# A change to a kernel

A Trainium2 kernel in Tile. Each change is traced through the code before it is run; then its result is given, and at the end why.

## The inputs

From the reference program:

~~~python
kernel_name = 'mk_seq_preln_d2_jaxref_r4_9f7fee'
~~~

The reference program's inputs, by name, type and shape:

~~~text
L0_attn_inputs: float32 [8, 1024, 256]
L0_attn_attn_mask: bool [256, 256]
L0_attn_Wq: float32 [256, 256]
L0_attn_bq: float32 [256]
L0_attn_Wk: float32 [256, 256]
L0_attn_bk: float32 [256]
L0_attn_Wv: float32 [256, 256]
L0_attn_bv: float32 [256]
L0_attn_Wo: float32 [256, 256]
L0_attn_bo: float32 [256]
L0_attn_ln1_g: float32 [256]
L0_attn_ln1_b: float32 [256]
L0_attn_W1: float32 [256, 1024]
L0_attn_b1: float32 [1024]
L0_attn_W2: float32 [1024, 256]
L0_attn_b2: float32 [256]
L0_attn_ln2_g: float32 [256]
L0_attn_ln2_b: float32 [256]
L0_ffn_w1: float32 [256, 1024]
L0_ffn_b1: float32 [1024]
L0_ffn_w2: float32 [1024, 256]
L0_ffn_b2: float32 [256]
L1_attn_W_qkv: float32 [768, 256]
L1_attn_b_qkv: float32 [768]
L1_ffn_w_gate: float32 [704, 256]
L1_ffn_w_up: float32 [704, 256]
L1_ffn_w_down: float32 [256, 704]
~~~

## The kernel

This version passes the check below.

~~~python
from contextlib import ExitStack
import concourse.bass as bass
import concourse.tile as tile
from concourse import mybir
from concourse._compat import with_exitstack
from concourse.masks import make_block_diagonal, make_identity, make_upper_triangular
F32 = mybir.dt.float32
I32 = mybir.dt.int32
BF16 = mybir.dt.bfloat16
AF = mybir.ActivationFunctionType
ALU = mybir.AluOpType
AX = mybir.AxisListType
P = 128
D = 256
H = 16
DH = D // H
FF = 1024
NF = FF // P
INTER = 704
V_PADS = 6
W_FF = 5
QB = 16
G = 4
GT = G * P
LN_EPS = 1e-5
ATT_EPS = 1e-6
INTER_TILES = [(t * P, min(P, INTER - t * P)) for t in range((INTER + P - 1) // P)]
@with_exitstack
def block_stack_kernel(ctx: ExitStack, tc: tile.TileContext, a: dict, out: bass.AP):
    nc = tc.nc
    x_dram = a["L0_attn_inputs"]
    B, L, _ = x_dram.shape
    NCH = L // P
    NG = NCH // G
    const = ctx.enter_context(tc.tile_pool(name="const", bufs=1))
    big = ctx.enter_context(tc.tile_pool(name="big", bufs=1))
    wk = ctx.enter_context(tc.tile_pool(name="wk", bufs=2))
    sm = ctx.enter_context(tc.tile_pool(name="sm", bufs=4))
    hbm = ctx.enter_context(tc.tile_pool(name="hbm", bufs=1, space=bass.MemoryType.DRAM))
    ps = ctx.enter_context(tc.tile_pool(name="ps", bufs=6, space=bass.MemoryType.PSUM))
    pt = ctx.enter_context(tc.tile_pool(name="pt", bufs=2, space=bass.MemoryType.PSUM))
    def mm_bank():
        bank = ps.tile([P, 512], F32, tag="mm", name="mm")
        return bank
    def t256(name):
        t = wk.tile([P, D], F32, tag="t256", name=name, bufs=9)
        return t
    def t512(name):
        t = wk.tile([P, 512], F32, tag="t512", name=name, bufs=13)
        return t
    def t704(name):
        t = wk.tile([P, INTER], F32, tag="t704", name=name, bufs=3)
        return t
    def kept(shape, name, bufs):
        t = big.tile(shape, F32, tag=name, name=name, bufs=bufs)
        return t
    def small(shape, name, bufs=4):
        t = sm.tile(shape, F32, tag=name, name=name, bufs=bufs)
        return t
    def load_row(name, width):
        t = const.tile([P, width], F32, tag=f"b_{name}", name=f"b_{name}")
        nc.sync.dma_start(out=t, in_=a[name].partition_broadcast(P))
        return t
    def load_tiles(name, width, kt):
        t = const.tile([P, kt, width], F32, tag=f"w_{name}", name=f"w_{name}")
        nc.sync.dma_start(out=t, in_=a[name].rearrange("(k p) n -> p k n", p=P))
        return t
    def load_cols(name, n):
        t = const.tile([P, n], F32, tag=f"c_{name}", name=f"c_{name}")
        nc.sync.dma_start(out=t, in_=a[name])
        return t
    ident = const.tile([P, P], F32, name="ident")
    make_identity(nc, ident)
    triu = const.tile([P, P], F32, name="triu")
    make_upper_triangular(nc, triu)
    bdiag = const.tile([P, P], F32, name="bdiag")
    make_block_diagonal(nc, bdiag, DH)
    parity = const.tile([P, 2], F32, name="parity")
    nc.vector.tensor_reduce(
        parity, bdiag.rearrange("p (g e d) -> p e g d", e=2, d=DH), AX.XY, ALU.max
    )
    neghalf = const.tile([P, 1], F32, name="neghalf")
    nc.vector.memset(neghalf, -0.5)
    one = const.tile([P, 1], F32, name="one")
    nc.vector.memset(one, 1.0)
    hsum = const.tile([P, 4, 32], F32, name="hsum")
    nc.vector.memset(hsum, 0.0)
    for b in range(4):
        nc.vector.tensor_copy(
            hsum[:, b, 8 * b : 8 * b + 8], bdiag.rearrange("p (h d) -> p h d", d=DH)[:, :, 0]
        )
    pos_i = const.tile([P, P], I32, name="pos_i")
    for t in range(G):
        nc.gpsimd.iota(
            pos_i[32 * t : 32 * t + 32, :], pattern=[[1, P]], base=t * P + 1, channel_multiplier=0
        )
    pos = const.tile([P, P], F32, name="pos")
    nc.vector.tensor_copy(pos, pos_i)
    rpos = const.tile([P, NG, P], F32, name="rpos")
    for g in range(NG):
        nc.vector.tensor_scalar(rpos[:, g, :], pos, float(g * GT), None, ALU.add)
    nc.vector.reciprocal(rpos, rpos)
    row_i = const.tile([P, 1], I32, name="row_i")
    nc.gpsimd.iota(row_i, pattern=[[0, 1]], base=0, channel_multiplier=1)
    nc.vector.tensor_scalar(row_i, row_i, 16, None, ALU.bitwise_and)
    src = const.tile([P, 1], F32, name="src")
    nc.vector.tensor_copy(src, row_i)
    nc.vector.tensor_scalar(src, src, 1.0 / 16.0, None, ALU.mult)
    sink = const.tile([P, 1], F32, name="sink")
    nc.vector.tensor_scalar(sink, src, -1.0, 1.0, ALU.mult, ALU.add)
    sign = const.tile([P, 1], F32, name="sign")
    nc.vector.tensor_scalar(sign, src, 2.0, -1.0, ALU.mult, ALU.add)
    upper = const.tile([P, 1], F32, name="upper")
    nc.vector.tensor_scalar(upper, sink, 3e38, 1.0, ALU.mult, ALU.add)
    lower = const.tile([P, 1], F32, name="lower")
    nc.vector.tensor_scalar(lower, upper, -1.0, None, ALU.mult)
    same = const.tile([P, G, 32], F32, name="same")
    nc.vector.tensor_reduce(
        same[:, 0, :], ident.rearrange("p (t r) -> p r t", r=32), AX.X, ALU.add
    )
    front = const.tile([P, G, 32], F32, name="front")
    nc.vector.memset(front, 0.0)
    for t in range(1, G):
        nc.vector.tensor_copy(same[:, t, :], same[:, 0, :])
        nc.vector.tensor_copy(front[: 32 * t, t, :], same[: 32 * t, 0, :])
    v_pads = []
    for i in range(V_PADS):
        v = const.tile([P, H, 32], F32, name=f"v_pad{i}")
        nc.gpsimd.memset(v, 0.0)
        v_pads.append(v)
    def load_x(s, g):
        xg = kept([P, G, D], "xg", 2)
        nc.sync.dma_start(
            out=xg,
            in_=x_dram[s, g * GT : (g + 1) * GT, :].rearrange("(c p) d -> p c d", p=P),
        )
        return xg
    x_next = load_x(0, 0)
    wqkv = const.tile([P, 2, 3 * D], F32, name="wqkv")
    bqk1 = const.tile([P, 4], F32, name="bqk1")
    for i, n in enumerate("qkv"):
        nc.sync.dma_start(
            out=wqkv[:, :, i * D : (i + 1) * D],
            in_=a[f"L0_attn_W{n}"].rearrange("(k p) n -> p k n", p=P),
        )
        if n != "v":
            nc.sync.dma_start(
                out=bqk1[:, 2 * i : 2 * i + 2],
                in_=a[f"L0_attn_b{n}"].rearrange("(k p) -> p k", p=P),
            )
    bv1 = load_row("L0_attn_bv", D)
    wo = load_tiles("L0_attn_Wo", D, 2)
    bo = load_row("L0_attn_bo", D)
    ln1g, ln1b = load_row("L0_attn_ln1_g", D), load_row("L0_attn_ln1_b", D)
    b1 = load_cols("L0_attn_b1", NF)
    b2 = load_row("L0_attn_b2", D)
    ln2g, ln2b = load_row("L0_attn_ln2_g", D), load_row("L0_attn_ln2_b", D)
    fb1 = load_cols("L0_ffn_b1", NF)
    fb2 = load_row("L0_ffn_b2", D)
    wv3 = const.tile([P, 2, D], F32, name="wv3")
    nc.sync.dma_start(
        out=wv3, in_=a["L1_attn_W_qkv"][:, 2 * D :].rearrange("(k p) n -> p k n", p=P)
    )
    bsm = load_cols("L1_attn_b_qk", 4)
    bsv = load_row("L1_attn_b_v", D)
    wqk = const.tile([P, 2, D], F32, name="wqk")
    bqk = const.tile([P, 2], F32, name="bqk")
    wgT = const.tile([P, 2, INTER], F32, name="wgT")
    wuT = const.tile([P, 2, INTER], F32, name="wuT")
    wdT = const.tile([P, len(INTER_TILES), D], F32, name="wdT")
    def ln_stats(src):
        st = small([P, 6], "ln_st")
        nc.vector.bn_stats(st, src)
        mv = small([P, 2], "ln_mv")
        nc.vector.bn_aggr(mv, st)
        ve = small([P, 1], "ln_ve")
        nc.gpsimd.tensor_scalar(ve, mv[:, 1:2], LN_EPS, 1.0, ALU.add, ALU.mult)
        rstd = small([P, 1], "ln_rstd")
        nc.gpsimd.tensor_tensor(rstd, ve, neghalf, ALU.pow)
        return mv[:, 0:1], rstd
    def layernorm(dst, src):
        mean, rstd = ln_stats(src)
        nc.vector.tensor_scalar(dst, src, mean, rstd, ALU.subtract, ALU.mult)
    def layernorm_affine(dst, src, gain, shift):
        mean, rstd = ln_stats(src)
        nc.vector.scalar_tensor_tensor(src, src, mean, gain, ALU.subtract, ALU.mult)
        nc.vector.scalar_tensor_tensor(dst, src, rstd, shift, ALU.mult, ALU.add)
    def transposed(dst, srcs, copy):
        bank = pt.tile([P, 4, P], F32, tag="tr", name="tr")
        for i, src in enumerate(srcs):
            nc.tensor.transpose(bank[:, i, :], src, ident)
        copy(dst, bank[:, : len(srcs), :])
    def halves(t):
        return [t[:, 0:P], t[:, P : 2 * P]]
    def two(t):
        return t.rearrange("p (k t) -> p k t", k=2)
    def ffn(inT, wa, ba, func, wb, finish):
        acc = None
        before = None
        for f in range(NF + 1):
            hidden = None
            if f < NF:
                w = big.tile([P, 2 * D], F32, tag="w_ff", name="w_ff", bufs=W_FF)
                cols = slice(f * P, (f + 1) * P)
                nc.sync.dma_start(
                    out=two(w[:, :D]), in_=a[wa][:, cols].rearrange("(k p) n -> p k n", p=P)
                )
                nc.sync.dma_start(out=w[:, D:], in_=a[wb][cols, :])
                bank = mm_bank()
                for k in range(2):
                    nc.tensor.matmul(
                        bank,
                        lhsT=w[:, k * P : (k + 1) * P],
                        rhs=inT[:, k, :],
                        start=k == 0,
                        stop=k == 1,
                    )
                hidden = t512("hidden"), w
                nc.scalar.activation(hidden[0], bank, func, bias=ba[:, f : f + 1])
            if before is not None:
                h, w = before
                acc = acc or [mm_bank(), mm_bank()]
                for c in range(G):
                    half = c % 2
                    nc.tensor.matmul(
                        acc[c // 2][:, half * D : (half + 1) * D],
                        lhsT=h[:, c * P : (c + 1) * P],
                        rhs=w[:, D:],
                        start=f == 1 and half == 0,
                        stop=f == NF,
                        skip_group_check=True,
                    )
            before = hidden
            yield
        for c in range(G):
            half = c % 2
            finish(c, acc[c // 2][:, half * D : (half + 1) * D])
            yield
    def blocks(t, width):
        return t[:, :width].rearrange("p (b e) -> p b e", e=QB)
    def wide(v, rows, nb):
        return v.unsqueeze(2).to_broadcast([rows, nb, QB])
    def fp4_exact(src, dst, rows, width, temp):
        nb = width // QB
        src, dst = src[:rows, :width], dst[:rows, :width]
        amax = small([P, D // QB], "q_amax", 2)[:rows, :nb]
        nc.vector.tensor_reduce(
            amax, blocks(src, width), AX.X, ALU.max, apply_absolute_value=True
        )
        s = small([P, D // QB], "q_s", 2)[:rows, :nb]
        r = small([P, D // QB], "q_r", 2)[:rows, :nb]
        nc.vector.tensor_scalar(s, amax, 1.0 / 6.0, None, ALU.mult)
        nc.vector.scalar_tensor_tensor(r, s, -4.0, amax, ALU.mult, ALU.add)
        nc.vector.scalar_tensor_tensor(r, s, -2.0, r, ALU.mult, ALU.add)
        nc.vector.scalar_tensor_tensor(s, r, 1.0 / 6.0, s, ALU.mult, ALU.add)
        nc.vector.tensor_scalar(s, s, 1e-12, None, ALU.max)
        mag = temp("q_mag")[:rows, :width]
        nc.scalar.activation(mag, src, AF.Abs)
        nc.scalar.activation(src, src, AF.Sign)
        lo = temp("q_lo")[:rows, :width]
        hi = temp("q_hi")[:rows, :width]
        over = temp("q_over")[:rows, :width]
        def above(dst_, mid):
            nc.vector.scalar_tensor_tensor(
                blocks(dst_, width), wide(s, rows, nb), mid, blocks(mag, width), ALU.mult, ALU.is_lt
            )
        def add_above(acc, mid):
            above(over, mid)
            nc.vector.tensor_tensor(acc, acc, over, ALU.add)
        above(hi, 5.0)
        nc.vector.tensor_scalar(hi, hi, 2.0, None, ALU.mult)
        above(lo, 0.25)
        for mid in (3.5, 2.5):
            add_above(hi, mid)
        for mid in (0.75, 1.25, 1.75):
            add_above(lo, mid)
        nc.vector.scalar_tensor_tensor(lo, hi, 2.0, lo, ALU.mult, ALU.add)
        nc.vector.tensor_scalar(s, s, 0.5, None, ALU.mult)
        nc.vector.tensor_tensor(blocks(lo, width), blocks(lo, width), wide(s, rows, nb), ALU.mult)
        nc.gpsimd.tensor_tensor(dst, lo, src, ALU.mult)
    def fp4(src, width):
        nb = width // QB
        src = src[:, :width]
        amax = small([P, INTER // QB], "x_amax", 2)[:, :nb]
        nc.vector.tensor_reduce(
            amax, blocks(src, width), AX.X, ALU.max, apply_absolute_value=True
        )
        sc = small([P, INTER // QB], "x_s", 2)[:, :nb]
        nc.vector.tensor_scalar(sc, amax, 1.0 / 6.0, 1e-12, ALU.mult, ALU.max)
        rc = small([P, INTER // QB], "x_r", 2)[:, :nb]
        nc.vector.reciprocal(rc, sc)
        nc.vector.scalar_tensor_tensor(
            blocks(src, width), blocks(src, width), 1.0 - 2.0**-23, wide(rc, P, nb), ALU.mult, ALU.mult
        )
        c = wk.tile([P, INTER], BF16, tag="q_c", name="q_c", bufs=2)[:, :width]
        nc.scalar.activation(c, src, AF.Square, scale=(2.0**22 / 6.0) ** 0.5)
        nc.vector.tensor_scalar(c, c, 2.0**22 * 4.0 / 3.0, None, ALU.add)
        nc.vector.tensor_tensor(src, src, c, ALU.add)
        nc.vector.tensor_tensor(src, src, c, ALU.subtract)
        nc.vector.tensor_tensor(blocks(src, width), blocks(src, width), wide(sc, P, nb), ALU.mult)
    def fp4_weights():
        pieces = []
        for name, dstT in (("L1_ffn_w_gate", wgT), ("L1_ffn_w_up", wuT)):
            for r0, rows in INTER_TILES:
                raw = t256("w_raw")
                nc.sync.dma_start(out=raw[:rows, :], in_=a[name][r0 : r0 + rows, :])
                quant = t256("w_quant")
                fp4_exact(raw, quant, rows, D, t256)
                pieces.append(
                    [
                        (dstT[:, k, r0 : r0 + rows], quant[:rows, k * P : (k + 1) * P])
                        for k in range(2)
                    ]
                )
                yield from turn_weights(pieces, 1)
        for n in range(2):
            for c0 in range(0, INTER, D):
                width = min(D, INTER - c0)
                raw = t256("w_raw")
                nc.sync.dma_start(
                    out=raw[:, :width],
                    in_=a["L1_ffn_w_down"][n * P : (n + 1) * P, c0 : c0 + width],
                )
                quant = t256("w_quant")
                fp4_exact(raw, quant, P, width, t256)
                piece = []
                for f0 in range(0, width, P):
                    rows = min(P, width - f0)
                    dst = wdT[:rows, (c0 + f0) // P, n * P : (n + 1) * P]
                    piece.append((dst, quant[:, f0 : f0 + rows]))
                pieces.append(piece)
                yield from turn_weights(pieces, 1)
        yield from turn_weights(pieces, 0)
    def turn_weights(pieces, left):
        while len(pieces) > left:
            bank = pt.tile([P, 4, P], F32, tag="tr", name="tr")
            for k, (dst, src) in enumerate(pieces.pop(0)):
                rows, cols = src.shape
                nc.tensor.transpose(bank[:cols, k, :rows], src, ident[:rows, :rows])
                nc.scalar.copy(dst, bank[:cols, k, :rows])
        yield
    def softmax_weights():
        turned = []
        for i in range(2):
            raw = two(t512("wqk_raw"))
            nc.sync.dma_start(
                out=raw,
                in_=a["L1_attn_W_qkv"][:, i * D : (i + 1) * D].rearrange("(k p) n -> p k n", p=P),
            )
            t = two(t512("wqk_T"))
            for f in range(2):
                transposed(
                    t[:, f, :].rearrange("p (k t) -> p k t", k=2),
                    [raw[:, k, f * P : (f + 1) * P] for k in range(2)],
                    nc.scalar.copy,
                )
            turned.append(t)
        for e in range(2):
            bank = mm_bank()
            for f in range(2):
                nc.tensor.matmul(
                    bank[:, :D],
                    lhsT=turned[0][:, f, e * P : (e + 1) * P],
                    rhs=turned[1][:, f, :],
                    start=f == 0,
                    stop=f == 1,
                )
            nc.scalar.mul(wqk[:, e, :], bank[:, :D], 1.0 / 16.0)
            bank = mm_bank()
            for f in range(2):
                nc.tensor.matmul(
                    bank[:, 0:1],
                    lhsT=turned[1][:, f, e * P : (e + 1) * P],
                    rhs=bsm[:, f : f + 1],
                    start=f == 0,
                    stop=f == 1,
                )
            nc.scalar.mul(bqk[:, e : e + 1], bank[:, 0:1], 1.0 / 16.0)
    def v_columns(v, pairs):
        return bass.AP(
            tensor=v.tensor,
            offset=v.offset + 64 * pairs.start,
            ap=[list(v.ap[0]), [64, len(pairs)], [64 - DH, 2], [1, DH]],
        )
    def staggered(stages, n):
        for step in range(n + len(stages) - 1):
            for k in range(len(stages) - 1, -1, -1):
                if 0 <= step - k < n:
                    stages[k](step - k)
                    yield
    weight_pieces = fp4_weights()
    def head_sums(prods):
        bank = mm_bank()[:, :P]
        for b, prod in enumerate(prods):
            for t in range(G):
                nc.tensor.matmul(
                    bank[32 * t : 32 * t + 32, :],
                    lhsT=hsum[:, b, :],
                    rhs=prod[:, t * P : (t + 1) * P],
                    start=b == 0,
                    stop=b == 3,
                    skip_group_check=True,
                )
        return bank
    def spread(packed, tiles):
        flat = hbm.tile([32, GT], F32, tag="packed", name="packed", bufs=4)
        nc.sync.dma_start(out=flat.rearrange("r (t l) -> t r l", l=P), in_=packed)
        out = {}
        for b in tiles:
            t = out[b] = t512("spread")
            nc.sync.dma_start(
                out=t,
                in_=bass.AP(
                    tensor=flat.tensor,
                    offset=flat.offset + 8 * b * GT,
                    ap=[[GT, 8], [0, DH], [1, GT]],
                ),
            )
        return out
    def running(out, cur, carry, b, first, last):
        nc.vector.tensor_tensor_scan(
            out,
            one.to_broadcast([P, GT]),
            cur,
            ATT_EPS if first else carry[:, b : b + 1],
            ALU.mult,
            ALU.add,
        )
        if not last:
            nc.vector.tensor_copy(carry[:, b : b + 1], out[:, GT - 1 :])
    next_pad = 0
    def linear_attention(s, g, past, res, hT):
        nonlocal x_next, next_pad
        xg = x_next
        if (s, g) != (B - 1, NG - 1):
            x_next = load_x(s + (g + 1) // NG, (g + 1) % NG)
        first, last = g == 0, g == NG - 1
        if first:
            past["cur"] = small([P, 4], "carry_cur", 2)
            past["w"] = small([P, 4], "carry_w", 2)
        n0T = two(kept([P, 2 * GT], "inT", 3))
        vs = []
        for i in range(G):
            n0 = t256("n0")
            layernorm(n0, xg[:, i, :])
            here = slice(i * P, (i + 1) * P)
            transposed(n0T[:, :, here], halves(n0), nc.scalar.copy)
            rc = kept([P, D], "res", 16)
            nc.gpsimd.tensor_tensor(rc, n0, bo, ALU.add)
            res.append(rc)
            bank = mm_bank()
            for k in range(2):
                nc.tensor.matmul(
                    bank[:, :D],
                    lhsT=n0T[:, k, here],
                    rhs=wqkv[:, k, 2 * D :],
                    start=k == 0,
                    stop=k == 1,
                )
            v = t256("v")
            nc.vector.tensor_tensor(v, bank[:, :D], bv1, ALU.add)
            vs.append(v)
            yield
        cur = []
        for b in range(4):
            bank = mm_bank()
            for k in range(2):
                nc.tensor.matmul(
                    bank,
                    lhsT=wqkv[:, k, b * P : (b + 1) * P],
                    rhs=n0T[:, k, :],
                    start=k == 0,
                    stop=k == 1,
                )
            t = kept([P, GT], "qk", 6)
            nc.scalar.activation(t, bank, AF.Sigmoid, bias=bqk1[:, b : b + 1])
            cur.append(t)
            yield
        prods = [None] * 4
        for b in (2, 0, 3, 1):
            other = (b + 2) % 4
            prods[other] = t512("prod")
            running(prods[other], cur[b], past["cur"], b, first, last)
            nc.vector.scalar_tensor_tensor(
                prods[other], cur[other], ATT_EPS, prods[other], ALU.add, ALU.mult
            )
            yield
        bank = head_sums(prods)
        r1 = small([P, P], "r1", 2)
        nc.vector.reciprocal(r1, bank)
        flow = small([P, P], "flow", 2)
        nc.vector.scalar_tensor_tensor(flow, pos, float(g * GT), r1, ALU.add, ALU.mult)
        weighted = spread(flow, (2, 0, 3, 1))
        yield
        for b in (2, 0, 3, 1):
            other = (b + 2) % 4
            w = weighted[b]
            nc.vector.tensor_tensor(w, cur[b], w, ALU.mult)
            prods[other] = t512("prod")
            running(prods[other], w, past["w"], b, first, last)
            nc.vector.scalar_tensor_tensor(
                prods[other], cur[other], ATT_EPS, prods[other], ALU.add, ALU.mult
            )
            yield
        bank = head_sums(prods)
        e = small([P, P], "e", 2)
        nc.vector.tensor_tensor(e, bank, rpos[:, g, :], ALU.mult)
        nc.vector.tensor_scalar(e, e, upper, lower, ALU.min, ALU.max)
        total = small([P, 1], "total", 2)
        nc.scalar.activation(e, e, AF.Exp, scale=sign, accum_out=total)
        yield
        bank = mm_bank()[:, 0:1]
        nc.tensor.matmul(
            bank, lhsT=front.rearrange("p t r -> p (t r)"), rhs=total, start=True, stop=first
        )
        if not first:
            nc.tensor.matmul(
                bank,
                lhsT=same.rearrange("p t r -> p (t r)"),
                rhs=past["total"],
                start=False,
                stop=True,
            )
        if not last:
            if not first:
                nc.vector.tensor_tensor(total, total, past["total"], ALU.add)
            past["total"] = total
        ahead = small([P, 1], "ahead", 2)
        nc.scalar.copy(ahead, bank)
        div = small([P, P], "div", 2)
        nc.vector.tensor_tensor_scan(div, src.to_broadcast([P, P]), e, ahead, ALU.mult, ALU.add)
        nc.vector.tensor_scalar(div, div, sink, None, ALU.add)
        nc.vector.reciprocal(div, div)
        nc.vector.scalar_tensor_tensor(e, pos, float(g * GT), e, ALU.add, ALU.mult)
        nc.vector.tensor_scalar(e, e, src, None, ALU.mult)
        nc.vector.scalar_tensor_tensor(e, r1, sink, e, ALU.mult, ALU.add)
        scale = small([P, P], "scale", 2)
        nc.vector.tensor_tensor(scale, e, div, ALU.mult)
        wide_scale = spread(scale, (0, 1))
        bank = pt.tile([P, 4, P], F32, tag="tr", name="tr")
        nc.tensor.transpose(bank[:, 0, :], scale, ident)
        comp = small([P, G, 32], "comp", 2)
        nc.scalar.copy(comp, bank[:, 0, :].rearrange("p (t r) -> p t r", r=32))
        yield
        pads = []
        for i in range(G):
            pad = v_pads[(next_pad + i) % V_PADS]
            nc.vector.tensor_tensor(
                v_columns(pad, range(H // 2)),
                vs[i].rearrange("p (j e d) -> p j e d", e=2, d=DH),
                comp[:, i, H:].rearrange("p (j e) -> p j e", e=2).unsqueeze(3)
                .to_broadcast([P, H // 2, 2, DH]),
                ALU.mult,
            )
            pads.append(pad)
            yield
        next_pad += G
        for b in range(2):
            nc.vector.tensor_tensor(cur[b], cur[b], wide_scale[b], ALU.mult)
        yield
        scored, hs = {}, {}
        def score(i):
            here = slice(i * P, (i + 1) * P)
            qz = t512("qz").rearrange("p (k e t) -> p k e t", k=2, e=2)
            for k in range(2):
                for e in range(2):
                    nc.scalar.activation(
                        qz[:, k, e, :], cur[k][:, here], AF.Copy, scale=parity[:, e : e + 1]
                    )
            scored[i] = []
            for r in range(4):
                rows = slice(32 * r, 32 * r + 32)
                bank = mm_bank()
                for k in range(2):
                    nc.tensor.matmul(
                        bank[:, k * D : (k + 1) * D],
                        lhsT=cur[2 + k][rows, here],
                        rhs=qz[rows, k, :, :],
                        start=True,
                        stop=True,
                    )
                sc = t512("sc").rearrange("p (n t) -> p n t", n=4)
                nc.vector.tensor_tensor(
                    sc,
                    bank.rearrange("p (n t) -> p n t", n=4),
                    triu.unsqueeze(1).to_broadcast([P, 4, P]),
                    ALU.mult,
                )
                scored[i].append(sc)
        def attend(i):
            here = slice(i * P, (i + 1) * P)
            kv, scores, pad = past.get("kv"), scored.pop(i), pads[i]
            bank = mm_bank()[:, :D]
            for k in range(2):
                if kv is not None:
                    nc.tensor.matmul(
                        bank[:, k * P : (k + 1) * P],
                        lhsT=kv[:, k, :],
                        rhs=cur[k][:, here],
                        start=k == 0,
                        stop=False,
                        skip_group_check=True,
                    )
            for k in range(2):
                for e in range(2):
                    for r in range(4):
                        nc.tensor.matmul(
                            bank[32 * r : 32 * r + 32, k * P : (k + 1) * P],
                            lhsT=pad[:, 8 * k + 2 * r + e, :],
                            rhs=scores[r][:, 2 * k + e, :],
                            start=kv is None and k == 0 and e == 0,
                            stop=k == 1 and e == 1,
                            skip_group_check=True,
                        )
            xo = hs[i] = two(t256("xo"))
            nc.scalar.copy(xo, two(bank))
            if last and i == G - 1:
                return
            kT = two(t256("k"))
            transposed(kT, [cur[2 + k][:, here] for k in range(2)], nc.scalar.copy)
            kvbank = mm_bank()
            for k in range(2):
                nc.tensor.matmul(
                    kvbank[:, k * P : (k + 1) * P],
                    lhsT=kT[:, k, :],
                    rhs=v_columns(pad, range(4 * k, 4 * k + 4)),
                    start=True,
                    stop=True,
                )
            new = two(t256("kv"))
            nc.vector.tensor_tensor(
                new,
                two(kvbank[:, :D]),
                bdiag.unsqueeze(1).to_broadcast([P, 2, P]),
                ALU.mult,
            )
            total = past["kv"] = wk.tile([P, 2, P], F32, tag="kv_sum", name="kv_sum", bufs=2)
            if kv is None:
                nc.gpsimd.tensor_copy(total, new)
            else:
                nc.gpsimd.tensor_tensor(total, kv, new, ALU.add)
        def project(i):
            bank = mm_bank()
            for k in range(2):
                nc.tensor.matmul(
                    bank[:, :D], lhsT=hs[i][:, k, :], rhs=wo[:, k, :], start=k == 0, stop=k == 1
                )
            u, rc = t256("u"), res[g * G + i]
            nc.vector.tensor_tensor(u, bank[:, :D], rc, ALU.add)
            hs[i] = t256("h")
            layernorm_affine(hs[i], u, ln1g, ln1b)
            nc.gpsimd.tensor_tensor(rc, hs[i], b2, ALU.add)
        def turn(i):
            transposed(hT[:, :, i * P : (i + 1) * P], halves(hs.pop(i)), nc.scalar.copy)
        yield from staggered([score, attend, project, turn], G)
    def dense(s, g, res, hT, n2T, vt):
        nT = two(kept([P, 2 * GT], "inT", 3))
        def finish(i, y):
            c = g * G + i
            xr = t256("xr")
            nc.sync.dma_start(out=xr, in_=x_dram[s, c * P : (c + 1) * P, :])
            nc.gpsimd.tensor_tensor(xr, xr, ln2b, ALU.add)
            u, xc = t256("u"), res[c]
            nc.vector.tensor_tensor(u, y, xc, ALU.add)
            layernorm_affine(xc, u, ln2g, xr)
            n = t256("n")
            layernorm(n, xc)
            transposed(nT[:, :, i * P : (i + 1) * P], halves(n), nc.scalar.copy)
            nc.gpsimd.tensor_tensor(xc, xc, fb2, ALU.add)
        yield from ffn(hT, "L0_attn_W1", b1, AF.Gelu, "L0_attn_W2", finish)
        n2 = two(kept([P, 2 * GT], "n2T", 4))
        n2T.append(n2)
        vg = kept([P, G, D], "vt", 4)
        vt.append(vg)
        def finish(i, y):
            xc = res[g * G + i]
            nc.vector.tensor_tensor(xc, y, xc, ALU.add)
            n = t256("n")
            layernorm(n, xc)
            here = slice(i * P, (i + 1) * P)
            transposed(n2[:, :, here], halves(n), nc.scalar.copy)
            bank = mm_bank()
            for k in range(2):
                nc.tensor.matmul(
                    bank[:, :D], lhsT=n2[:, k, here], rhs=wv3[:, k, :], start=k == 0, stop=k == 1
                )
            nc.vector.tensor_tensor(vg[:, i, :], bank[:, :D], bsv, ALU.add)
        yield from ffn(nT, "L0_ffn_w1", fb1, AF.Relu, "L0_ffn_w2", finish)
    def attention_and_fp4(s, res, n2T, vt):
        probs, normed, hids = {}, {}, {}
        def attention(c):
            g, i = divmod(c, G)
            qT = two(t256("qT"))
            bank = mm_bank()
            for e in range(2):
                for k in range(2):
                    nc.tensor.matmul(
                        bank[:, e * P : (e + 1) * P],
                        lhsT=wqk[:, k, e * P : (e + 1) * P],
                        rhs=n2T[g][:, k, i * P : (i + 1) * P],
                        start=k == 0,
                        stop=k == 1,
                    )
            for e in range(2):
                nc.scalar.activation(
                    qT[:, e, :], bank[:, e * P : (e + 1) * P], AF.Identity, bias=bqk[:, e : e + 1]
                )
            mx = small([P, NG], "mx")
            banks = []
            for kb in range(NG):
                bank = mm_bank()
                for e in range(2):
                    nc.tensor.matmul(
                        bank, lhsT=qT[:, e, :], rhs=n2T[kb][:, e, :], start=e == 0, stop=e == 1
                    )
                nc.vector.tensor_reduce(mx[:, kb : kb + 1], bank, AX.X, ALU.max)
                banks.append(bank)
            nmax = small([P, 1], "nmax")
            nc.vector.tensor_reduce(nmax, mx, AX.X, ALU.max, negate=True)
            sums = small([P, NG], "sums")
            probs[c] = [sums]
            for kb in range(NG):
                prob = t512("prob")
                nc.scalar.activation(
                    prob, banks[kb], AF.Exp, bias=nmax, accum_out=sums[:, kb : kb + 1]
                )
                probs[c].append(prob)
        def values(c):
            sums, *prob = probs.pop(c)
            probT = []
            for kb in range(NG):
                tp = t512("probT").rearrange("p (k t) -> p k t", k=G)
                transposed(
                    tp,
                    [prob[kb][:, j * P : (j + 1) * P] for j in range(G)],
                    nc.scalar.copy if kb % 2 else nc.vector.tensor_copy,
                )
                probT.append(tp)
            rsum = small([P, 1], "rsum")
            nc.vector.tensor_reduce(rsum, sums, AX.X, ALU.add)
            nc.vector.reciprocal(rsum, rsum)
            bank = mm_bank()
            for j in range(NCH):
                nc.tensor.matmul(
                    bank[:, :D],
                    lhsT=probT[j // G][:, j % G, :],
                    rhs=vt[j // G][:, j % G, :],
                    start=j == 0,
                    stop=j == NCH - 1,
                )
            nc.vector.scalar_tensor_tensor(res[c], bank[:, :D], rsum, res[c], ALU.mult, ALU.add)
            n = normed[c] = t256("n3")
            layernorm(n, res[c])
            fp4(n, D)
        def gate(c):
            xqT = two(t256("xqT"))
            transposed(xqT, halves(normed.pop(c)), nc.scalar.copy)
            hid = hids[c] = t704("hid")
            for j0 in range(0, INTER, INTER // 2):
                cols = slice(j0, j0 + INTER // 2)
                gb, ub = mm_bank()[:, : INTER // 2], mm_bank()[:, : INTER // 2]
                for bank, wT in ((gb, wgT), (ub, wuT)):
                    for k in range(2):
                        nc.tensor.matmul(
                            bank,
                            lhsT=xqT[:, k, :],
                            rhs=wT[:, k, cols],
                            start=k == 0,
                            stop=k == 1,
                        )
                nc.scalar.activation(hid[:, cols], gb, AF.Silu)
                nc.vector.tensor_tensor(hid[:, cols], hid[:, cols], ub, ALU.mult)
            fp4(hid, INTER)
        def down(c):
            hid = hids.pop(c)
            hqT = [t512("hqT").rearrange("p (k t) -> p k t", k=4) for _ in range(2)]
            transposed(hqT[0], [hid[:, f0 : f0 + P] for f0, _ in INTER_TILES[:4]], nc.scalar.copy)
            bank = pt.tile([P, 4, P], F32, tag="tr", name="tr")
            for k, (f0, rows) in enumerate(INTER_TILES[4:]):
                nc.tensor.transpose(bank[:rows, k, :], hid[:, f0 : f0 + rows], ident)
                nc.scalar.copy(hqT[1][:rows, k, :], bank[:rows, k, :])
            bank = mm_bank()
            for k, (f0, rows) in enumerate(INTER_TILES):
                nc.tensor.matmul(
                    bank[:, :D],
                    lhsT=hqT[k // 4][:rows, k % 4, :],
                    rhs=wdT[:rows, k, :],
                    start=k == 0,
                    stop=k == len(INTER_TILES) - 1,
                )
            y = t256("y")
            nc.vector.tensor_tensor(y, bank[:, :D], res[c], ALU.add)
            nc.sync.dma_start(out=out[s, c * P : (c + 1) * P, :], in_=y)
        yield from staggered([attention, values, gate, down], NCH)
    def merged(parts):
        done = [0] * len(parts)
        total = sum(n for _, n in parts)
        for _ in range(total):
            i = min(
                (i for i in range(len(parts)) if done[i] < parts[i][1]),
                key=lambda i: (done[i] + 0.5) / parts[i][1],
            )
            done[i] += 1
            next(parts[i][0], None)
        for part, _ in parts:
            for _ in part:
                pass
    def some(pieces, n):
        for _ in range(n):
            next(pieces, None)
            yield
    seqs = [{"past": {}, "res": [], "n2T": [], "vt": []} for _ in range(B)]
    flows, inputs = B * NG, {}
    for period in range(flows + 3):
        parts = []
        if period < flows:
            s, g = divmod(period, NG)
            q = seqs[s]
            inputs[period] = two(kept([P, 2 * GT], "inT", 3))
            parts.append((linear_attention(s, g, q["past"], q["res"], inputs[period]), 41))
        if 0 < period <= flows:
            s, g = divmod(period - 1, NG)
            q = seqs[s]
            parts.append((dense(s, g, q["res"], inputs.pop(period - 1), q["n2T"], q["vt"]), 26))
        if period == 0:
            softmax_weights()
        if period < 3:
            parts.append((some(weight_pieces, 7), 7))
        else:
            s, g = divmod(period - 3, NG)
            if g == 0:
                q = seqs[s]
                later = attention_and_fp4(s, q["res"], q["n2T"], q["vt"])
            parts.append((some(later, 2 * NCH), 2 * NCH))
        merged(parts)
        if period == 2:
            for _ in weight_pieces:
                pass
def layout(inputs):
    import numpy as np
    a = {
        k: np.ascontiguousarray(v)
        for k, v in inputs.items()
        if k not in ("L0_attn_attn_mask", "L1_attn_W_qkv", "L1_attn_b_qkv")
    }
    for name in ("L0_attn_b1", "L0_ffn_b1"):
        a[name] = np.ascontiguousarray(a[name].reshape(NF, P).T)
    w, b = np.asarray(inputs["L1_attn_W_qkv"]), np.asarray(inputs["L1_attn_b_qkv"])
    a["L1_attn_W_qkv"] = np.ascontiguousarray(w.T)
    a["L1_attn_b_qk"] = np.ascontiguousarray(b[: 2 * D].reshape(4, P).T)
    a["L1_attn_b_v"] = np.ascontiguousarray(b[2 * D :])
    return a
def program(arrays):
    import concourse.bacc as bacc
    nc = bacc.Bacc("TRN2", target_bir_lowering=False, num_devices=1)
    args = {
        n: nc.dram_tensor(f"in_{n}_dram", v.shape, mybir.dt.from_np(v.dtype), kind="ExternalInput").ap()
        for n, v in arrays.items()
    }
    out = nc.dram_tensor("out_0_dram", arrays["L0_attn_inputs"].shape, F32, kind="ExternalOutput").ap()
    with tile.TileContext(nc) as tc:
        block_stack_kernel(tc, args, out)
    return nc
def kernel(**inputs):
    from concourse.bass_utils import run_bass_kernel_spmd
    arrays = layout(inputs)
    nc = program(arrays)
    r = run_bass_kernel_spmd(nc, [{f"in_{n}_dram": v for n, v in arrays.items()}], core_ids=[0])
    return r.results[0]["out_0_dram"]
~~~

## The check

Each version is built for the chip and then run in the instruction-level simulator with its race detector on. The run must end, and the outputs must be finite and agree with the reference within bounds. A version can fail by a data race, a semaphore race, a deadlock, NaN or inf, wrong values, a read of memory that it has not written, or a refusal by the build. The simulator fills memory that was never written with NaN and refuses most reads of bytes that still belong to an earlier tile. Tile gives a tile its slot at its first write; tiles of one tag take their slots in the order in which the code first writes them, while other ready work may be reordered; a deadlock over slots is found when the kernel is built. The race detector takes semaphore waits and drains, with what follows from them, as order. Queue order serves between TensorE's matmuls and transposes, except in the row-tile case below; on another engine it does not order a compute instruction's write after an earlier compute instruction's read, whatever the distance. It also counts as data races, when nothing orders them, two engines on one PSUM bank and 32-partition quadrant, reads included; two matmuls from different row tiles of one tiling mode into one bank and quadrant; and two Pool instructions in which different Q7 cores both read or both write the same 16 partitions, the cores being counted from each operand's start partition. A wait on an engine's compute instruction covers its earlier compute instructions. Most reads of SBUF or PSUM bytes last written under another tensor's name are refused, padding included.

## Change 1, to the kernel above

~~~diff
--- before.py
+++ after.py
@@ -194,7 +194,7 @@
         return [t[:, 0:P], t[:, P : 2 * P]]
     def two(t):
         return t.rearrange("p (k t) -> p k t", k=2)
-    def ffn(inT, wa, ba, func, wb, finish):
+    def ffn(inT, wa, ba, func, wb, done):
         acc = None
         before = None
         for f in range(NF + 1):
@@ -206,7 +206,7 @@
                     out=two(w[:, :D]), in_=a[wa][:, cols].rearrange("(k p) n -> p k n", p=P)
                 )
                 nc.sync.dma_start(out=w[:, D:], in_=a[wb][cols, :])
-                bank = mm_bank()
+                bank = mm_bank()[:, : 2 * P]
                 for k in range(2):
                     nc.tensor.matmul(
                         bank,
@@ -215,26 +215,23 @@
                         start=k == 0,
                         stop=k == 1,
                     )
-                hidden = t512("hidden"), w
+                hidden = t256("hidden"), w
                 nc.scalar.activation(hidden[0], bank, func, bias=ba[:, f : f + 1])
             if before is not None:
                 h, w = before
-                acc = acc or [mm_bank(), mm_bank()]
-                for c in range(G):
-                    half = c % 2
+                if acc is None:
+                    acc = mm_bank()
+                    done.append(acc)
+                for c in range(2):
                     nc.tensor.matmul(
-                        acc[c // 2][:, half * D : (half + 1) * D],
+                        acc[:, c * D : (c + 1) * D],
                         lhsT=h[:, c * P : (c + 1) * P],
                         rhs=w[:, D:],
-                        start=f == 1 and half == 0,
+                        start=f == 1 and c == 0,
                         stop=f == NF,
                         skip_group_check=True,
                     )
             before = hidden
-            yield
-        for c in range(G):
-            half = c % 2
-            finish(c, acc[c // 2][:, half * D : (half + 1) * D])
             yield
     def blocks(t, width):
         return t[:, :width].rearrange("p (b e) -> p b e", e=QB)
@@ -653,39 +650,73 @@
         def turn(i):
             transposed(hT[:, :, i * P : (i + 1) * P], halves(hs.pop(i)), nc.scalar.copy)
         yield from staggered([score, attend, project, turn], G)
+    def beside(pieces, others):
+        for _ in pieces:
+            yield
+            if next(others, others) is not others:
+                yield
+        for _ in others:
+            yield
+    norms_left = iter(())
     def dense(s, g, res, hT, n2T, vt):
+        nonlocal norms_left
         nT = two(kept([P, 2 * GT], "inT", 3))
-        def finish(i, y):
-            c = g * G + i
-            xr = t256("xr")
-            nc.sync.dma_start(out=xr, in_=x_dram[s, c * P : (c + 1) * P, :])
-            nc.gpsimd.tensor_tensor(xr, xr, ln2b, ALU.add)
-            u, xc = t256("u"), res[c]
-            nc.vector.tensor_tensor(u, y, xc, ALU.add)
-            layernorm_affine(xc, u, ln2g, xr)
-            n = t256("n")
-            layernorm(n, xc)
-            transposed(nT[:, :, i * P : (i + 1) * P], halves(n), nc.scalar.copy)
-            nc.gpsimd.tensor_tensor(xc, xc, fb2, ALU.add)
-        yield from ffn(hT, "L0_attn_W1", b1, AF.Gelu, "L0_attn_W2", finish)
         n2 = two(kept([P, 2 * GT], "n2T", 4))
         n2T.append(n2)
         vg = kept([P, G, D], "vt", 4)
         vt.append(vg)
-        def finish(i, y):
-            xc = res[g * G + i]
-            nc.vector.tensor_tensor(xc, y, xc, ALU.add)
-            n = t256("n")
-            layernorm(n, xc)
-            here = slice(i * P, (i + 1) * P)
-            transposed(n2[:, :, here], halves(n), nc.scalar.copy)
-            bank = mm_bank()
-            for k in range(2):
-                nc.tensor.matmul(
-                    bank[:, :D], lhsT=n2[:, k, here], rhs=wv3[:, k, :], start=k == 0, stop=k == 1
-                )
-            nc.vector.tensor_tensor(vg[:, i, :], bank[:, :D], bsv, ALU.add)
-        yield from ffn(nT, "L0_ffn_w1", fb1, AF.Relu, "L0_ffn_w2", finish)
+        def norms_1(half, acc):
+            ns = {}
+            def add(j):
+                c = g * G + 2 * half + j
+                xr = t256("xr")
+                nc.sync.dma_start(out=xr, in_=x_dram[s, c * P : (c + 1) * P, :])
+                nc.gpsimd.tensor_tensor(xr, xr, ln2b, ALU.add)
+                u, xc = t256("u"), res[c]
+                nc.vector.tensor_tensor(u, acc[0][:, j * D : (j + 1) * D], xc, ALU.add)
+                layernorm_affine(xc, u, ln2g, xr)
+            def norm(j):
+                xc = res[g * G + 2 * half + j]
+                n = ns[j] = t256("n")
+                layernorm(n, xc)
+                nc.gpsimd.tensor_tensor(xc, xc, fb2, ALU.add)
+            def turn(j):
+                i = 2 * half + j
+                transposed(nT[:, :, i * P : (i + 1) * P], halves(ns[j]), nc.scalar.copy)
+            return staggered([add, norm, turn], 2)
+        def norms_2(half, acc):
+            ns = {}
+            def norm(j):
+                xc = res[g * G + 2 * half + j]
+                nc.vector.tensor_tensor(xc, acc[0][:, j * D : (j + 1) * D], xc, ALU.add)
+                n = ns[j] = t256("n")
+                layernorm(n, xc)
+            def turn(j):
+                i = 2 * half + j
+                here = slice(i * P, (i + 1) * P)
+                transposed(n2[:, :, here], halves(ns[j]), nc.scalar.copy)
+                bank = mm_bank()
+                for k in range(2):
+                    nc.tensor.matmul(
+                        bank[:, :D],
+                        lhsT=n2[:, k, here],
+                        rhs=wv3[:, k, :],
+                        start=k == 0,
+                        stop=k == 1,
+                    )
+                nc.vector.tensor_tensor(vg[:, i, :], bank[:, :D], bsv, ALU.add)
+            return staggered([norm, turn], 2)
+        for norms, src, ws in (
+            (norms_1, hT, ("L0_attn_W1", b1, AF.Gelu, "L0_attn_W2")),
+            (norms_2, nT, ("L0_ffn_w1", fb1, AF.Relu, "L0_ffn_w2")),
+        ):
+            for half in range(2):
+                acc = []
+                here = slice(2 * half * P, (2 * half + 2) * P)
+                yield from beside(ffn(src[:, :, here], *ws, acc), norms_left)
+                norms_left = norms(half, acc)
+        if g == NG - 1:
+            yield from norms_left
     def attention_and_fp4(s, res, n2T, vt):
         probs, normed, hids = {}, {}, {}
         def attention(c):
@@ -821,7 +852,7 @@
         if 0 < period <= flows:
             s, g = divmod(period - 1, NG)
             q = seqs[s]
-            parts.append((dense(s, g, q["res"], inputs.pop(period - 1), q["n2T"], q["vt"]), 26))
+            parts.append((dense(s, g, q["res"], inputs.pop(period - 1), q["n2T"], q["vt"]), 56))
         if period == 0:
             softmax_weights()
         if period < 3:
~~~

### Trace

1. The hunks, in order.
 - `ffn` signature: `finish` becomes `done`, a list.
 - `ffn` bank: `mm_bank()[:, : 2 * P]`, 256 of 512 fp32 columns, tag "mm" (6 banks).
 - `ffn` body: `hidden` moves from tag t512 (13 slots) to t256 (9 slots). One `acc` bank replaces two and is appended to `done`. The finishing loop is gone.
 - `beside` and `norms_left`: new generator plumbing.
 - `dense`: two FFNs of two halves each. `norms_1` and `norms_2` are staggered and run beside the following half, the last one beside the next group's first half unless `g == NG - 1`.
 - `merged` weight for dense: 26 becomes 56.

2. Arguments and scope. `ws = (wa, ba, func, wb)` followed by `acc` matches `ffn(inT, wa, ba, func, wb, done)`. Inside `ffn`, `acc` is a local tile; in `dense` it is a list, fresh for each half, bound as a parameter of `norms(half, acc)`. `g`, `s` and `res` belong to the `dense` call that made the closure, so a norm deferred into the next period still addresses its own group. `next(others, others) is not others` is true for a yielded None and false once the generator is exhausted.

3. Shapes. `src[:, :, here]` is [128, 2, 256], so `rhs=inT[:, k, :]` is [128, 256] into a 256-column bank. `hidden` is [128, 256], and `h[:, c * P : (c + 1) * P]` for c = 0, 1 covers it. All operands are SBUF into PSUM for TensorE, and PSUM into SBUF for ScalarE. Legal.

4. Accumulation in one bank. At f = 1, c = 0, `start=f == 1 and c == 0` is true. The Trainium skill's PSUM page says this clears the written bits of the whole 2 KiB bank over the written quadrants. The c = 1 matmul then finds clear bits in columns 256..511 and overwrites; for f = 2..8 both add. TensorE writes land in issue order, so the clear precedes the c = 1 write. Each of the 512 columns gets eight contributions, so the sums keep their values.

5. Does any half read nT before it is written? Half 0 of FFN 1 runs beside the old `norms_left`. Half 1 runs beside `norms_1(0)`, whose turns write nT columns 0..255. FFN 2 half 0 reads those, beside `norms_1(1)`, which writes 256..511. FFN 2 half 1 reads those, beside `norms_2(0)`. `beside` drains with `for _ in others`, so every writer precedes its reader in the code and Tile tracks the dependency.

6. Is `norms_2(1)` finished before attention uses n2T and vt? `attention_and_fp4` starts at period 3, and its `n2T[kb]` for all `kb < NG` implies NG = 2 from the printed schedule. Group 0 of sequence 0 is dense in period 1, and its last norms run in period 2's first half. Group 1 reaches `if g == NG - 1: yield from norms_left` in period 2, and `merged` exhausts each part it is given. The next sequence receives an exhausted generator. n2T, vt and res are complete before period 3.

7. inT (3 slots). First writes within a period run n0T, nT, hT of the new group. While hT(p-1) is still read by FFN 1 half 1, nT already takes a slot: hT(p-1), n0T(p), nT make three. The new hT is first written at linear-attention yield 30, and n0T's last readers are the qk matmuls at yields 4..7. That slot comes free; no cycle.

8. mm (6 banks). Two acc banks may be held, the old one until `add(1)` or `norm(1)` and the current one; formerly two were held as well. The old acc's readers need res and at most a t256 tile. At f = 1 the bank is written before acc, so acc follows it. Four banks remain for the rest.

9. t256 (9 slots) is the tight place. In periods 1 and 2, linear attention holds four `v` tiles until the pads, and `fp4_exact` first writes raw, mag, hi, lo, over: five at once, exactly 9. Anything else held must be releasable without a later t256 tile. Held extras: the previous `w_quant`, released by the turn that follows the same piece; `hidden`; and `ns[j]`.

10. Can `hidden` be stuck behind `over`? Its readers are the next ffn step, with at most one norms step between. Period 2's keys (done + 0.5)/n give D1 .009, L0 .012, D2 .027, L1 .037, D3 .045, L2 .061, D4 .063, W0 .071, D5 .080, L3 .085. At W0 three v tiles and hidden_1 are held, while n_0 has its turn already emitted at D4. D5 releases hidden_1 before L3's n0 enters the order. Count: 3 + 5 = 8, fits.

11. W2 at .357 falls between D20 (f = 3) and D21 (turn 0 of `norms_1(0)`). Held: 4 v, the previous quant, n_0, hidden_3. The quant goes by the pt tile of W2's own turn, n_0 by D21's transposes, hidden_3 by D22's matmuls into an acc already placed; linear attention at that point uses no t256. Then 4 + 5 = 9 fits. W1 (.214, between f7 and f8) holds only hidden_7 extra. At W3 (.5) the pads are releasing the v tiles. W4 and later have no v, and a few such as xo, h, hidden: below the limit after releases.

12. Periods 3 onward have no weight temporaries. 4 v, n3, hidden, n_0, xr and u make 9, and n3, hidden and n_0 release through transposes or matmuls. t512 loses a user, so its pressure falls.

13. Races. The old acc is read by VectorE while TensorE writes other live tiles, which lie in other banks. In-place `xc` updates across VectorE and Pool are tracked by Tile. No Pool operand moves partition. The yield weights 56 against 52, 56 or 60 alter only the interleaving.

14. Weighing. No order, shape or value fault was found. The riskiest access is `hidden = t256("hidden"), w`, a new long-lived user of a tag with no spare slot; it is closed by `lhsT=h[:, c * P : (c + 1) * P]` in the next ffn step, which, once acc is placed, waits on no later t256 tile. The residual risk is a slot deadlock in an interleaving not followed here. The forecast is a pass.

Verdict before the run: it passes the check (chance of passing: 77 in 100).

### Result

The version passed the check. It also gave the right result on a Trainium2 chip.

## Why change 1 passed

A near version read memory that it had not written, or went out of bounds:

~~~text
RuntimeError: Attempt to read data for sbuf tensor n2T_2337 (id: 538) accessed memory that's partially uninitialized
~~~

From that version to this one:

~~~diff
--- before.py
+++ after.py
@@ -716,4 +716,6 @@
                 yield from beside(ffn(src[:, :, here], *ws, acc), norms_left)
                 norms_left = norms(half, acc)
+        if g == NG - 1:
+            yield from norms_left
     def attention_and_fp4(s, res, n2T, vt):
         probs, normed, hids = {}, {}, {}
@@ -852,6 +854,4 @@
             q = seqs[s]
             parts.append((dense(s, g, q["res"], inputs.pop(period - 1), q["n2T"], q["vt"]), 56))
-        elif period == flows + 1:
-            parts.append((norms_left, 4))
         if period == 0:
             softmax_weights()
~~~

The place most easily broken is the last half of a sequence's last group. Its norms are left in `norms_left`, for the next `dense` call to run. `norms_2(1)` writes columns 256..511 of n2T, and `attention(0)` reads every group in full: `rhs=n2T[kb][:, e, :]` for each `kb`.

In the passing version `if g == NG - 1:` / `yield from norms_left` finishes them inside the same `dense` part. `merged` exhausts its parts before the period ends, and attention starts a period later.

The near version lacks that line: the next `dense` call carries those norms, or, after the last group of all, a separate part at `period == flows + 1` does. The printed schedule fits NG = 2, hence NCH = 8, so attention's first step has key 0.5/16 = 0.031. The turns writing those columns come later in code order: 3.5/56 = 0.0625 and 7.5/56 = 0.134 if another `dense` call carries them, or after 0.5/4 = 0.125 if the separate part does. Attention thus precedes the writes, matching "partially uninitialized" on `n2T_2337`. The message names the tensor, not the read; in the code, the first read of n2T traced before its columns are written is that of the last group by `attention(0)`.

The deciding rule is that Tile's dependencies follow the order of the code: a read traced before its writer does not wait for it. The refusal of unwritten bytes is the stated check's.

The trace in hindsight. The forecast was right. Step 6 decided it: it quoted `yield from norms_left` and placed the norms before period 3. One slip is in step 13: "56 against 52, 56 or 60". With NG = 2, as step 6 holds, group 0 yields 13+15+15+9 = 52 and group 1 yields 56+4 = 60; 56 does not occur. It changes nothing, since `merged` drains the rest. Step 11's "W1 (.214, between f7 and f8) holds only hidden_7 extra" leaves out the previous `w_quant` that step 9 lists, as does step 10's list at W0; the turn in the same weight step releases it. Step 8 allows the old acc's readers "at most a t256 tile", but `add` first writes two, `xr` and then `u`. Steps 9 to 12 sampled slot pressure at a few points, and step 12 left out several t256 users; the pass settles that the build found no slot cycle.

To carry over. When a generator's tail is deferred into a later part, check that every full-tile reader is traced after the drain, by comparing the keys of `merged` across the period where the reader starts.
